# A change to a kernel

A Trainium2 kernel in raw Bass. Each change is traced through the code before it is run; then its result is given, and at the end why.

## The inputs

The reference program's inputs, by name, type and shape:

~~~text
L0_attn_x: float32 [8, 512, 128]
L0_attn_W_q: float32 [128, 128]
L0_attn_W_dkv: float32 [128, 32]
L0_attn_W_uk: float32 [32, 128]
L0_attn_W_uv: float32 [32, 128]
L0_attn_W_o: float32 [128, 128]
L0_attn_ln_gamma: float32 [32]
L0_attn_ln_beta: float32 [32]
L0_ffn_router_weight: float32 [32, 128]
L0_ffn_router_bias: float32 [32]
L0_ffn_gate_w: float32 [32, 64, 128]
L0_ffn_up_w: float32 [32, 64, 128]
L0_ffn_down_w: float32 [32, 128, 64]
L0_ffn_shared_gate_w: float32 [128, 128]
L0_ffn_shared_up_w: float32 [128, 128]
L0_ffn_shared_down_w: float32 [128, 128]
L1_attn_w_ln1: float32 [128]
L1_attn_w_ln2: float32 [128]
L1_attn_W_qkvz: float32 [128, 3072]
L1_attn_W_ba: float32 [128, 16]
L1_attn_conv_w: float32 [2048, 4]
L1_attn_dt_bias: float32 [8]
L1_attn_A_log: float32 [8]
L1_attn_gate_norm_w: float32 [128]
L1_attn_W_out: float32 [1024, 128]
L1_attn_W_router: float32 [128, 8]
L1_attn_W_gate_e: float32 [8, 128, 64]
L1_attn_W_up_e: float32 [8, 128, 64]
L1_attn_W_down_e: float32 [8, 64, 128]
L1_ffn_w_router: float32 [128, 8]
L1_ffn_w1: float32 [8, 128, 512]
L1_ffn_b1: float32 [8, 512]
L1_ffn_w2: float32 [8, 512, 128]
L1_ffn_b2: float32 [8, 128]
~~~

## The kernel

This version passes the check below. Parts that the changes do not touch are left out, as marked.

~~~python
from contextlib import ExitStack
import numpy as np
import concourse.bass as bass
from concourse import mybir
F32 = mybir.dt.float32
BF16 = mybir.dt.bfloat16
ALU = mybir.AluOpType
ACT = mybir.ActivationFunctionType
AX = mybir.AxisListType.X
P = 128
LOOPS = 8
B, S, D = 8, 512, 128
NT = S // P
NH, HD = 16, 8
NP = NH // 2
# ... lines 16 to 19 left out
HK, HV = 4, 8
NQKV = 2 * HK + HV
E1, I1 = 8, 64
PR1 = E1 * I1 // P
EF, IF = 8, 512
# ... lines 25 to 34 left out
WEIGHTS = {
# ... lines 36 to 43 left out
    "ln1": ([D, 1], F32), "ln2": ([D, 1], F32), "Wqkvz": ([D, (NQKV + HV) * P], F32), "Wba": ([D, 2 * HV], F32),
    "convw": ([P, NQKV, 4], F32), "dtb": ([P, HV], F32), "alog": ([P, HV], F32), "gnw": ([P, 1], F32),
    "Wout": ([P, HV, D], F32), "r1": ([D, E1], F32), "ge1": ([D, PR1, P], F32), "ue1": ([D, PR1, P], F32),
# ... lines 47 to 59 stand in the diff
class Signal:
    def __init__(self, name, sem, per, base=0):
        self.name, self.sem, self.per, self.base, self.n = name, sem, per, base, 0
    def at(self, b, n, ahead=0):
        return self.sem, b * self.per + (n + self.base + ahead * self.per)
# ... lines 65 to 74 left out
def schedule_l0():
    order, n = [("gu", 0)], 0
# ... lines 77 to 100 left out
BS = 32
NB = P // BS
# ... lines 103 to 106 left out
def schedule_l1():
    made = [0, 0]
    def ffn(n):
        steps = []
        for _ in range(n):
# ... lines 112 to 120 left out
    order = [("qkv", 0), ("fh", 0), ("gelu", 0), ("gg",), ("fh", 1), ("gelu", 1), ("taps", 0), ("qkv", 2), ("gc",), ("silu", 0)]
    order += [("fo", 0), ("fo", 1), ("taps", 2), ("qkv", 4), ("silu", 2), ("taps", 4), ("ssq", 0), ("qkv", 6), ("silu", 4)]
    order += [("taps", 6), ("ssq", 2), ("qkv", 8), ("silu", 6), ("ssq", 4), ("ssq", 6), ("scan", 0), ("stat",), ("scan", 1), ("gam",)]
    order += [("fh", 2), ("qkv", 10), ("prep", 0), ("gelu", 2), ("prep", 1), ("fo", 2), ("fh", 3), ("prep", 2), ("gelu", 3), ("fo", 3)]
    order += [("fh", 4), ("prep", 3), ("gelu", 4), ("rr",), ("facc", 0), ("fh", 5), ("gelu", 5), ("fo", 4), ("taps", 8), ("fh", 6)]
    order += [("fo", 5), ("gelu", 6), ("fh", 7), ("fo", 6), ("gelu", 7), ("taps", 10), ("silu", 8), ("qkv", 12), ("fo", 7), ("taps", 12)]
    order += [("silu", 10), ("qkv", 14), ("taps", 14), ("cz", 0), ("cz", 1), ("silu", 12), ("silu", 14), ("sz", 0), ("sz", 1)]
    order += [("fh", 8), ("gelu", 8), ("sub", 0)]
# ... lines 129 to 143 stand in the diff
    order += [("moe1", 0), ("gT",), ("gz",), ("moe1", 1), ("down1", 0), ("gr",), ("moe1", 2), ("gzT",), ("down1", 1), ("gfe",)]
    order += [("moe1", 3), ("gba",), ("down1", 2), ("gab",), ("gpick",), ("moe1_last",)]
    assert made == [EF * FC, EF * FC], made
    return order
def build(nc, x_in, w_last, out, weights, scratch, per, sizes):
# ... lines 149 to 152 left out
    with ExitStack() as ctx:
        def sb(name, shape, dt=F32):
            return ctx.enter_context(nc.sbuf_tensor(name, shape, dt))
# ... lines 156 to 162 left out
        W = {n: sb("w_" + n, shape, dt) for n, (shape, dt) in WEIGHTS.items() if n not in FIRST}
        bank = [ctx.enter_context(nc.psum_tensor(f"bank{i}", [P, 512], F32)) for i in range(8)]
# ... lines 165 to 169 left out
        at = [0]
        def cut(shape, dt=F32, parts=P):
            n = int(np.prod(shape))
            words = n if dt == F32 else n // 2
            a = arena[0:parts, at[0]:at[0] + words]
            at[0] += words
            assert at[0] <= ARENA, at
            if dt != F32:
                a = a.bitcast(dt)
            if len(shape) == 4:
                a = a.rearrange("p (a b c d) -> p a b c d", a=shape[0], b=shape[1], c=shape[2])
            if len(shape) == 2:
                a = a.rearrange("p (a b) -> p a b", a=shape[0])
            if len(shape) == 3:
                a = a.rearrange("p (a b c) -> p a b c", a=shape[0], b=shape[1])
            return a
# ... lines 186 to 219 left out
        at[0] = l0_end - 10 * S
        SG = cut([2, S]); HDT = cut([2, S])
        assert at[0] <= l0_end
        at[0] = 0
# ... lines 224 to 228 left out
        wfT = cut([S], parts=EF)
# ... lines 230 to 232 left out
        XT = cut([NT, HV, P]); NTr = cut([NT, HV, P]); QKD = cut([NT, HV, P])
# ... lines 234 to 241 left out
        prod = cut([16 * 16])
        kd = cut([HV, P]); vb = cut([HV, P]); sz01 = cut([2, HV, P]); oo = cut([HV, P]); coreT = cut([HV, P])
        sz = lambda c: (sz01, sz23)[c // 2][:, c % 2]
        GH = cut([2, S]); facc = cut([NT, D])
        SQ = vb.rearrange("p (u a) b -> p u (a b)", u=2)
        here = at[0]
# ... lines 248 to 256 stand in the diff
        hT, hbuf = qkT[:, 0, :], zz
        SG1, HDT1, HID1 = CV, coreT.rearrange("p (u a) b -> p u (a b)", u=2), GH
        wr = lf; wt1 = wfT
        names = """x_in d_mid d_x1 d_w0 d_w1 d_ws d_wb0 d_wb1 d_wb2 d_wb3 d_wb4 d_wb5 d_wb6 d_gs d_gr d_n d_blk d_xs d_xt d_xu a_xr g_init weights_a weights_m weights_b setup_v setup_a out_ready out_dma
            v_link v_tlink v_flink v_var g_rstd v_xn p_xnT a_xnT p_q p_lat v_q v_k v_lat p_latT v_latT p_k p_v a_v
            v_lvar g_lrstd a_lexp v_lsfc v_w0 p_w0T v_wt v_qs3 v_ks3 d_scrq d_scrk d_q d_k
            p_gate p_up a_sg v_t v_hid p_down p_max v_max v_nm p_mT v_nmt v_nm3 d_scrm d_m d_m2
# ... lines 264 to 270 stand in the diff
        s = {n: sig(n) for n in names}
        reuse = [n for n in names if n[:2] in ("p_", "a_", "v_", "g_") and n != "g_init"]
        s.update({n: sig(n, reuse[i] if i < len(reuse) else None) for i, n in enumerate(late_names)})
        L0, L1 = schedule_l0(), schedule_l1()
        ticks = []
        def wait_alone(engine, sem, value):
            engine.wait_ge(sem, value)
            engine.tensor_tensor(tick[:, len(ticks) % 96:len(ticks) % 96 + 1], nhalf[:, 0:1], nhalf[:, 0:1], ALU.add)
            ticks.append(engine)
        nothing = lambda *a: None
# ... lines 281 to 293 left out
        block = ctx.enter_context(nc.Block())
        @block.sync
        def _(sp_):
# ... lines 297 to 322 left out
            def scratch_in(b, k):
                if k:
                    sp_.wait_ge(*s["p_score"].at(b, 12 * NQ))
                for name, scr, dst, kinds in (("q", scrq, QS, QSPLIT), ("k", scrk, KS, KSPLIT)):
                    if name == "k":
                        sp_.wait_ge(*s["d_scrk"].at(b, 32, k))
                    for hh in range(2):
                        for t, kind in enumerate(kinds):
                            rows = 64 * hh + HD * t
                            part = bass.AP(tensor=scr.tensor, offset=kind * P * S + hh * HD * S,
                                           ap=[[S, HD], [2 * HD * S, NP], [1, S]])
                            sp_.dma_start(dst[rows:rows + HD, :, :], part).then_inc(*s["d_" + name].up16)
            sp_.wait_ge(s["g_init"].sem, 3)
            ahead_of_loop(scratch_out, first_weights, scratch_in)
            with sp_.Fori(0, LOOPS) as b:
# ... lines 338 to 344 left out
                for half, landed in enumerate(("d_m", "d_m2")):
                    rows, np0 = slice(32 * half, 32 * half + 32), NP // 2 * half
                    sp_.wait_ge(*s["v_nm3"].at(b, half + 1))
                    sp_.dma_start(scrm[:, rows, :].rearrange("s p n -> p s n"), nm3[rows]).then_inc(*s["d_scrm"].up16)
# ... lines 349 to 370 left out
            with sp_.Fori(0, LOOPS) as b:
# ... lines 372 to 374 left out
                def blocks(t, k, pairs):
# ... lines 376 to 385 left out
                for pair in range(2):
                    sp_.wait_ge(*s["v_prep"].at(b, 4 * pair + 4))
# ... lines 388 to 390 left out
                sp_.wait_ge(*s["d_n"].at(b, 2 * NB * 16))
# ... lines 392 to 394 left out
                sp_.wait_ge(*s["v_sub"].at(b, 1))
                sp_.dma_start(scrx, Xs.rearrange("p a b -> p (a b)")).then_inc(*s["d_xs"].up16)
                sp_.wait_ge(*s["d_xs"].at(b, 16))
                for k in range(NB):
                    for dst, offset, count in blocks(XT, k, [(0, 1)]):
                        sp_.dma_start(dst, scratch_blocks(scrx, offset, count)).then_inc(*s["d_xt"].up16)
                for k in range(NB):
                    for dst, offset, count in blocks(XT, k, [(1, 1)]):
                        sp_.dma_start(dst, scratch_blocks(scrx, offset, count)).then_inc(*s["d_xu"].up16)
# ... lines 404 to 416 left out
        def _(pe):
# ... lines 418 to 420 left out
            def tr(dst, src, k=P):
                return nc.tensor.transpose(dst, src, W["ident"][0:k, 0:k])
# ... lines 423 to 465 left out
            with pe.Fori(0, LOOPS) as b:
                met = {}
                def need(name, n):
                    if met.get(name, 0) < n:
                        pe.wait_ge(*s[name].at(b, n))
                        met[name] = n
                def after(name, n, i):
# ... lines 473 to 494 left out
                def smax(n):
# ... lines 496 to 503 left out
                    mm(bk[:, 0:w], QS[o:o + KROWS, h // 2, qt * P:(qt + 1) * P], KS[o:o + KROWS, h // 2, 0:w],
                       start=True, stop=True, tile_position=(o, 0)).then_inc(*s["p_max"].up)
                def maxrows(half):
                    pe.wait_ge(*s["v_nm"].at(b, half + 1))
                    bk = after("v_max", 32 * half + 31, 0)
                    tr(bk[0:32, 0:P], nmx[:, 32 * half:32 * half + 32]).then_inc(*s["p_mT"].up)
# ... lines 510 to 530 left out
                def pv(g):
# ... lines 532 to 535 left out
                    for kt in range(NT):
                        for j in range(4):
                            slot, col = {0: (j % 2, 0), 1: (2 + j % 2, 0), 2: (4, 256 * (j % 2)), 3: (2 + j % 2, 384)}[kt]
                            slot += 5 * (j // 2) + 10 * (g % 2)
                            last = mm(bk[32 * j:32 * j + 32, kt * P:S], V32[:, kt, 4 * g + j, :],
                                      PT[:, slot, col:col + S - kt * P], start=(kt == 0), stop=(kt == NT - 1),
                                      tile_position=(0, 32 * j), skip_group_check=True)
# ... lines 543 to 558 left out
                steps = {"gu": gu, "wbd": wbd, "max": smax, "maxrows": maxrows, "exp": score, "pv": pv, "nd": nd,
# ... lines 560 to 563 left out
            pe.wait_ge(s["weights_b"].sem, 16 * len(LATE))
# ... lines 565 to 588 left out
            def pe_steps(b, late):
                met = {}
                def need(name, n):
                    if met.get(name, 0) < n:
                        pe.wait_ge(*s[name].at(b, n, late))
                        met[name] = n
                def after(name, n, i):
# ... lines 596 to 602 left out
                def gc():
# ... lines 604 to 609 left out
                    tr(bk[0:32, 128:256], g2).then_inc(*s["p_gc"].up)
# ... lines 611 to 635 left out
                def cz(c):
                    for i in range(2):
# ... lines 638 to 640 left out
                        mm(bk[:, :], zT[:, c * P:(c + 1) * P], W["Wqkvz"][:, w:w + 4 * P], start=True, stop=True
                           ).then_inc(*s["p_z"].up)
                def cv(c):
                    if c == 0:
                        need("a_qkv", NQKV)
                    for i in range(2):
                        bk = after(*(("v_o", 2 * c - 1 + i) if c else ("a_sz", 2 * NT - 1 + i)), 4 + i)
# ... lines 648 to 689 stand in the diff
                            bk = after("v_S", 2 * (c - 1) + i + 1, i)
                            for kh in range(2):
# ... lines 692 to 694 left out
                def so1(c):
# ... lines 696 to 702 left out
                def kt(c):
                    if c < NT - 1:
                        bk = after(*(("a_gh", 20), ("v_kd", 2), ("a_ct", 2))[c], 7)
                        for h in range(HK):
                            last = tr(bk[:, h * P:(h + 1) * P], qkT[:, HK + h, c * P:(c + 1) * P])
                        last.then_inc(*s["p_kt"].up)
                def sdl(c):
                    rhs = R if c else vb
# ... lines 711 to 717 stand in the diff
                                      start=True, stop=True)
                        last.then_inc(*s["p_dl"].up)
                def ss(c):
                    if c < NT - 1:
                        for i in range(2):
                            need("v_kd", 2 * c + i + 1)
# ... lines 724 to 728 left out
                def so2(c):
# ... lines 730 to 736 left out
                def ct(c):
# ... lines 738 to 745 left out
                def swo(c):
                    pe.wait_ge(*s["a_ct"].at(b, 2 * c + 2, late))
                    bk = bank[6]
                    for h in range(HV):
                        last = mm(bk[:, 0:P], coreT[:, h, :], W["Wout"][:, h, :], start=(h == 0), stop=(h == HV - 1))
                    last.then_inc(*s["p_wout"].up)
                def ffn_hid(f):
                    e, k = f // FC, f % FC
# ... lines 754 to 760 stand in the diff
                        pe.wait_ge(*s[f"d_w{e % 2}"].at(b, 16 * (e // 2 + 1), late))
                    mm(bank[HBANK[f]][:, :], wring[:, e % 2, k * P:(k + 1) * P], xn1T, start=True, stop=True
                       ).then_inc(*s["p_fh"].up)
                def ffn_out(f):
# ... lines 765 to 771 stand in the diff
                                  wring[:, e % 2, FC * P + k * D:FC * P + (k + 1) * D],
                                  start=(k == 0 and t == 0), stop=(k == FC - 1), skip_group_check=True)
                    last.then_inc(*s["p_fo"].up)
                def h2():
                    bk = after("a_u", 2 * NT - 1, 0)
# ... lines 777 to 802 left out
                def moe1(p):
                    bk = after(*((("v_lm1", 1), ("a_gh", EF * FC))[p] if p < 2 else ("a_sg1", p - 1)), 1 + p % 2)
                    mm(bk[:, :], W["ge1"][:, p, :], hT, start=True, stop=True).then_inc(*s["p_gate1"].up)
                    bk = after(*((("v_fo", 28), ("v_fo", 32))[p] if p < 2 else ("v_hid1", 2 * p - 3)), 5 - 2 * (p % 2))
                    mm(bk[:, :], W["ue1"][:, p, :], hT, start=True, stop=True).then_inc(*s["p_up1"].up)
# ... lines 808 to 810 left out
                    mm(bk[:, :], W["sel1"][:, p, :], W96b[:, :], start=True, stop=True).then_inc(*s["p_wb1"].up)
# ... lines 812 to 817 left out
            def first_part(b, k):
                pe.wait_ge(*s["v_hid1"].at(b, 0, k))
                pe.wait_ge(*s["v_zT"].at(b, 1, k))
                steps = pe_steps(b, k)
                for step in L1[:turn]:
                    steps.get(step[0], nothing)(*step[1:])
            def second_part(b, k):
                steps = pe_steps(b, k)
# ... lines 826 to 833 left out
        def _(act):
            fn = nc.scalar.activation
# ... lines 836 to 839 left out
            fn(neg_a[:, :], W["alog"][:], ACT.Exp).then_inc(s["setup_a"].sem, 1)
            act.wait_ge(s["setup_v"].sem, 2)
            def fT(b, k):
                act.wait_ge(*s["p_xnT"].at(b, 1, k))
                fn(xnT, bank[4][:, :], ACT.Copy).then_inc(*s["a_xnT"].up)
            def flatT(b, k):
                act.wait_ge(*s["v_lat"].at(b, 1, k))
                fn(sc0.rearrange("p a b -> p (a b)"), bank[5][:, 128:256], ACT.Exp, scale=-1.0).then_inc(*s["a_lexp"].up)
            ahead_of_loop(fT, flatT)
            with act.Fori(0, LOOPS) as b:
                act.wait_ge(*s["v_x1"].at(b, 0))
                fn(xr[:, :, :], x[:, :, :], ACT.Copy).then_inc(*s["a_xr"].up)
# ... lines 852 to 856 left out
                def gu(p):
# ... lines 858 to 860 left out
                    fn(SG[:, p % 2, :], bank[1][:, :], ACT.Silu).then_inc(*s["a_sg"].up)
                def expo(g, i):
# ... lines 863 to 868 left out
                    fn(PT[:, slot, col:col + w], bank[SBANK[n % 4]][:, 0:w], ACT.Exp, scale=float(HD) ** -0.5).then_inc(*s["a_p"].up)
                steps = {"gu": gu, "exp": expo, "fT": lambda: fT(b, 1), "flatT": lambda: flatT(b, 1)}
                for step in L0:
                    steps.get(step[0], nothing)(*step[1:])
            act.wait_ge(s["weights_b"].sem, 16 * len(LATE))
            act.wait_ge(*s["v_x1"].at(LOOPS, 0))
            def gT(b, k):
                act.wait_ge(*s["p_xn1T"].at(b, 1, k))
                fn(xn1T, bank[0][:, :], ACT.Copy).then_inc(*s["a_xn1T"].up)
            def gfe(b, k):
                act.wait_ge(*s["v_lm"].at(b, 1, k))
                fn(lf, lf, ACT.Exp).then_inc(*s["a_fe"].up)
            def gab(b, k):
                act.wait_ge(*s["v_ab"].at(b, 1, k))
                fn(ba, bank[0][:, 0:64].rearrange("p (t n) -> p t n", t=NT), ACT.Exp, scale=-1.0).then_inc(*s["a_eb"].up)
                fn(sp, sp, ACT.Exp, scale=-1.0).then_inc(*s["a_eab"].up)
                act.wait_ge(*s["a_eab"].at(b, 1, k))
                fn(sp, sp, ACT.Ln, bias=1.0).then_inc(*s["a_sp"].up)
            def act_steps(b, late):
                def qkv(m0):
                    for m in (m0, m0 + 1):
                        act.wait_ge(*s["p_qkv"].at(b, m + 1, late))
                        if m >= 4:
                            act.wait_ge(*s["a_qkv"].at(b, m - 3, late))
                        fn(CV[:, m % 4, :], bank[2 + m % 4][:, :], ACT.Copy, scale=W["convw"][:, m, 3:4]
                           ).then_inc(*s["a_cv"].up)
                def silu(m0):
                    for m in (m0, m0 + 1):
                        act.wait_ge(*s["v_cv"].at(b, m + 1, late))
                        dst = qkT[:, m, :] if m < 2 * HK else vT[:, m - 2 * HK, :]
                        fn(dst, CV[:, m % 4, :], ACT.Silu).then_inc(*s["a_qkv"].up)
                    for m in (m0, m0 + 1) if m0 < 2 * HK else ():
                        act.wait_ge(*s["a_qkv"].at(b, m + 1, late))
                        if m >= 2:
                            act.wait_ge(*s["p_ss"].at(b, m - 1, late))
                        fn(SQ[:, m % 2, :], qkT[:, m, :], ACT.Square).then_inc(*s["a_sq"].up)
                def gam():
                    act.wait_ge(*s["v_gT"].at(b, 1, late))
                    fn(eG.rearrange("p a b c -> p (a b c)"), bank[0][:, 0:96], ACT.Exp).then_inc(*s["a_eG"].up)
                    for i in range(2 * NT):
                        act.wait_ge(*s["v_scan"].at(b, i + 1, late))
                        fn(Gam[:, i, :], Gam[:, i, :], ACT.Exp).then_inc(*s["a_gam"].up)
                def cz(c):
                    if c == 2:
                        act.wait_ge(*s["d_xs"].at(b, 16, late))
                    for i in range(2):
                        act.wait_ge(*s["p_z"].at(b, 2 * c + i + 1, late))
                        fn(sz(c)[:, 4 * i:4 * i + 4, :].rearrange("p a b -> p (a b)"), bank[ZBANK[c] + i][:, :], ACT.Silu
                           ).then_inc(*s["a_sz"].up)
                def cv(c):
# ... lines 919 to 924 left out
                    for i in range(2):
                        act.wait_ge(*s["p_vt"].at(b, 2 * c + i + 1, late))
                        for kh in range(2):
                            last = fn(vb[:, 4 * i + 2 * kh:4 * i + 2 * kh + 2, :].rearrange("p a b -> p (a b)"),
# ... lines 929 to 943 stand in the diff
                            act.wait_ge(*s["p_o1"].at(b, 2 * (c - 1) + i + 1, late))
                            for j in range(4):
                                h = 4 * i + j
                                last = fn(o1s[:, h, :], bank[4 + i][:, j * P:(j + 1) * P], ACT.Copy,
                                          scale=eG[:, 0, c, h:h + 1])
                            last.then_inc(*s["a_o1"].up)
                def sdl(c):
# ... lines 951 to 956 left out
                def ct(c):
# ... lines 958 to 971 left out
                def h4():
                    act.wait_ge(*s["v_lm1"].at(b, 1, late))
                    fn(lf, lf, ACT.Exp).then_inc(*s["a_fe1"].up)
                def moe1(p):
# ... lines 976 to 978 left out
                    fn(SG1[:, p % 2, :], bank[1 + p % 2][:, :], ACT.Silu).then_inc(*s["a_sg1"].up)
# ... lines 980 to 983 left out
            def first_part(b, k):
                act.wait_ge(*s["v_hid1"].at(b, 0, k))
                steps = act_steps(b, k)
                for step in L1[:turn]:
                    steps.get(step[0], nothing)(*step[1:])
            def second_part(b, k):
                steps = act_steps(b, k)
# ... lines 991 to 998 left out
        def _(pool):
            tt = nc.gpsimd.tensor_tensor
# ... lines 1001 to 1007 left out
            def powers(b, k):
                pool.wait_ge(*s["v_var"].at(b, 1, k))
                tt(rstd[:, :], var4[:, :], nhalf[:, 0:NT], ALU.pow).then_inc(*s["g_rstd"].up)
                pool.wait_ge(*s["v_lvar"].at(b, 1, k))
                tt(rstd2, var42, nhalf[:, 0:NT], ALU.pow).then_inc(*s["g_lrstd"].up)
# ... lines 1013 to 1015 left out
            pool.wait_ge(s["weights_b"].sem, 16 * len(LATE))
            pool.wait_ge(*s["v_x1"].at(LOOPS, 0))
            def gn(b, k):
                pool.wait_ge(*s["v_var1"].at(b, 1, k))
                tt(rstd[:, :], var4[:, :], nhalf[:, 0:NT], ALU.pow).then_inc(*s["g_rstd1"].up)
            def gx(b, k):
                pool.wait_ge(*s["v_ms1"].at(b, 1, k))
                tt(rz, ssq, nhalf[:, 0:NT], ALU.pow).then_inc(*s["g_rz"].up)
            ahead_of_loop(gn, gx)
            with pool.Fori(0, LOOPS) as b:
                def rr_():
                    pool.wait_ge(*s["v_sse"].at(b, 1))
                    tt(rr.rearrange("p a b -> p (a b)"), sse.rearrange("p a b -> p (a b)"), nhalf[:, 0:32], ALU.pow
                       ).then_inc(*s["g_rr"].up)
                def gam():
                    pool.wait_ge(*s["v_st"].at(b, 1))
                    for i in range(2 * NT):
                        pool.wait_ge(*s["a_gam"].at(b, i + 1))
# ... lines 1034 to 1049 stand in the diff
                    for i in range(2):
                        pool.wait_ge(*s["v_o"].at(b, 2 * c + i + 1))
                        part = oo[:, 4 * i:4 * i + 4, :]
                        tt(core[:, 4 * i:4 * i + 4, :], part, part, ALU.mult).then_inc(*s["g_so"].up)
                def nrm1(c):
                    pool.wait_ge(*s["v_sr"].at(b, c + 1))
                    tt(rc8, so8, nhalf[:, 0:8], ALU.pow).then_inc(*s["g_rc"].up)
# ... lines 1057 to 1063 stand in the diff
        @block.vector
        def _(dve):
            v = nc.vector
# ... lines 1067 to 1097 left out
            def pick(link, k, topk, padded, n, res):
# ... lines 1099 to 1140 left out
                v.tensor_scalar(latT, bank[4][0:LAT, :], W["gam"][:, 0:1], W["bet"][:, 0:1], ALU.mult, ALU.add
                                ).then_inc(*s["v_latT"].up)
# ... lines 1143 to 1190 left out
            def dve_steps(b, k):
# ... lines 1192 to 1219 left out
                def maxrows(half):
                    rows = slice(32 * half, 32 * half + 32)
                    dve.wait_ge(*s["p_mT"].at(b, half + 1, k))
                    v.tensor_copy(nmt[rows], bank[0][0:32, 0:P]).then_inc(*s["v_nmt"].up)
                    dve.wait_ge(*s["v_nmt"].at(b, half + 1, k))
                    split3(link, nmt[rows], nmr[rows], nm3[rows]).then_inc(*s["v_nm3"].up)
# ... lines 1226 to 1244 left out
            def first_part(b, k):
                steps = dve_steps(b, k)
                for step in L0[:turn]:
                    steps.get(step[0], nothing)(*step[1:])
            def second_part(b, k):
                steps = dve_steps(b, k)
# ... lines 1251 to 1257 left out
            dve.wait_ge(s["weights_b"].sem, 16 * len(LATE))
# ... lines 1259 to 1315 left out
            def dve_steps(b, late, links):
# ... lines 1317 to 1325 left out
                def gcT():
                    dve.wait_ge(*s["p_gc"].at(b, 1, late))
                    v.tensor_copy(gT[:, 1:P], bank[0][0:NT * HV, 129:256]).then_inc(*s["v_gT"].up)
                def wfT_():
                    dve.wait_ge(*s["p_wfT"].at(b, 1, late))
                    v.tensor_copy(wfT, bank[0][0:EF, :]).then_inc(*s["v_wfT"].up)
                def taps(m0):
                    for k in (1, 2, 3):
                        for m in (m0, m0 + 1):
# ... lines 1335 to 1338 left out
                            cv = CV[:, m % 4, :]
# ... lines 1340 to 1342 left out
                            ins.then_inc(*(s["v_tap"] if k < 3 else s["v_cv"]).up)
# ... lines 1344 to 1348 left out
                        v.tensor_tensor_scan(Gam[:, i, :], Gam[:, i, :], W["floor"][:], 0.0, ALU.add, ALU.max
                                             ).then_inc(*s["v_scan"].up)
# ... lines 1351 to 1361 left out
                def stat2():
# ... lines 1363 to 1368 left out
                    v.tensor_tensor(rn, sse[:, :, HK:2 * HK], rr[:, :, HK:2 * HK], ALU.mult).then_inc(*s["v_st"].up)
                def prep(c):
                    for i in range(2):
# ... lines 1372 to 1378 left out
                        last.then_inc(*s["v_prep"].up)
                def sub(i):
# ... lines 1381 to 1384 left out
                    for k in range(*SUBS[i]):
                        n, m = k + 1, BS - 1 - k
                        pr = prod[:, 0:n * m].rearrange("p (a b) -> p a b", a=n)
                        link(v.tensor_tensor(pr, Xs[:, 0:n, k:k + 1].broadcast_to((P, n, m)),
                                             M[:, k:k + 1, n:BS].broadcast_to((P, n, m)), ALU.mult))
                        last = v.tensor_tensor(Xs[:, 0:n, n:BS], Xs[:, 0:n, n:BS], pr, ALU.add)
                        if k < BS - 2:
# ... lines 1392 to 1409 stand in the diff
                            dve.wait_ge(*s["p_w"].at(b, 2 * (c - 1) + i + 1, late))
                            dve.wait_ge(*s["a_vb"].at(b, 2 * c + i + 1, late))
# ... lines 1412 to 1417 left out
                def kt(c):
                    if c < NT - 1:
# ... lines 1420 to 1422 left out
                        for i in range(2):
                            ks = bank[7][:, i * 2 * P:(i + 1) * 2 * P].rearrange("p (k n) -> p k n", k=2)
                            la = v8(lamD[:, c, 4 * i:4 * i + 4]).unsqueeze(3).broadcast_to((P, 2, 2, P))
                            v.tensor_tensor(kd[:, 4 * i:4 * i + 4, :].rearrange("p (k r) n -> p k r n", k=2),
                                            ks.unsqueeze(2).broadcast_to((P, 2, 2, P)), la, ALU.mult).then_inc(*s["v_kd"].up)
                def ss(c):
# ... lines 1429 to 1441 left out
                def so2(c):
                    for i in range(2):
                        dve.wait_ge(*s["p_o2"].at(b, 2 * c + i + 1, late))
                        dst = oo[:, 4 * i:4 * i + 4, :].rearrange("p a b -> p (a b)")
                        if c:
                            dve.wait_ge(*s["a_o1"].at(b, 2 * (c - 1) + i + 1, late))
                            v.tensor_tensor(dst, o1s[:, 4 * i:4 * i + 4, :].rearrange("p a b -> p (a b)"),
                                            bank[4 + i][:, :], ALU.subtract).then_inc(*s["v_o"].up)
                        else:
                            v.tensor_scalar(dst, bank[4 + i][:, :], -1.0, None, ALU.mult).then_inc(*s["v_o"].up)
                def nrm1(c):
# ... lines 1453 to 1459 left out
                def nrm2(c, half):
                    if half == 0:
                        dve.wait_ge(*s["g_rc"].at(b, c + 1, late))
                        link(v.tensor_tensor(v8(rc8), v8(rc8), pairs(rqs[:, c, :]), ALU.mult))
                        dve.wait_ge(*s["a_sz"].at(b, 2 * c + 2, late))
# ... lines 1465 to 1471 left out
                def swo(c):
                    dve.wait_ge(*s["p_wout"].at(b, c + 1, late))
                    v.tensor_tensor(zz[:, c, :], xn1[:, c, :], bank[6][:, 0:P], ALU.add).then_inc(*s["v_h"].up)
                def accumulate(e):
                    dve.wait_ge(*s["p_fo"].at(b, FC * e + FC, late))
                    dve.wait_ge(*(s["v_fo"].at(b, 4 * e, late) if e else s["out_dma"].at(b, 0, late)))
                    if e > 5:
                        dve.wait_ge(*s["v_mid"].at(b, 1, late))
                    for t in range(NT):
                        ps = bank[OBANK[e]][:, t * P:(t + 1) * P]
                        if e == 0:
                            v.tensor_scalar(facc[:, t, :], ps, wf[:, t, 0:1], None, ALU.mult).then_inc(*s["v_fo"].up)
                        else:
                            v.scalar_tensor_tensor(out=facc[:, t, :], in0=ps, scalar=wf[:, t, e:e + 1],
                                                   in1=facc[:, t, :], op0=ALU.mult, op1=ALU.add).then_inc(*s["v_fo"].up)
                def h1():
                    dve.wait_ge(*s["v_h"].at(b, NT, late))
                    link(v.tensor_tensor(x1[:, :, :], x1[:, :, :], zz, ALU.add))
                    dve.wait_ge(*s["v_fo"].at(b, 24, late))
# ... lines 1491 to 1528 left out
                def moe1_last():
                    dve.wait_ge(*s["p_down1"].at(b, PR1, late))
                    dve.wait_ge(*s["v_fo"].at(b, 4 * EF, late))
# ... lines 1532 to 1538 stand in the diff
                         "gpick": lambda: gpick(b, late + 1)}
            turn = L1.index(("sub", 3)) + 1
            def first_part(b, k):
                steps = dve_steps(b, k, "v_link1")
                for step in L1[:turn]:
                    steps.get(step[0], nothing)(*step[1:])
            def second_part(b, k):
                steps = dve_steps(b, k, "v_tlink1")
                for step in L1[turn:]:
                    steps.get(step[0], nothing)(*step[1:])
            ahead_of_loop(gn, gx, gz, gr, gzT, gfe, gab, gpick, first_part)
            with dve.Fori(0, LOOPS - 1) as b:
                second_part(b, 0)
                first_part(b, 1)
# ... lines 1553 to 1559 stand in the diff
    half = HD // 2
    inv = (1.0 / 10000.0 ** (np.arange(half, dtype=np.float32) / half)).astype(np.float32)
    ang = np.arange(S, dtype=np.float32)[None, :] * inv[d % half][:, None]
# ... lines 1563 to 1575 left out
    def sel(experts, pairs):
        a = np.zeros((96, pairs, P))
        for e in range(experts):
            for part in range(3):
                a[32 * part + e, e // 2, (e % 2) * 64:(e % 2) * 64 + 64] = 1.0
# ... lines 1581 to 1587 stand in the diff
    return c
def lay_out(a):
    perm = np.arange(D).reshape(NH, 2, HD // 2)[:, ::-1].reshape(D)
    rows = lambda v, n=P: np.broadcast_to(v[None, :], (n, v.shape[0]))
# ... lines 1592 to 1650 left out
~~~

## The check

Each version is built for the chip and then run in the instruction-level simulator with its race detector on. The run must end, and the outputs must be finite and agree with the reference within bounds. A version can fail by a data race, a semaphore race, a deadlock, NaN or inf, wrong values, a read of memory that it has not written, or a refusal by the build. The simulator fills memory that was never written with NaN and refuses most reads of bytes that still belong to an earlier tile.

## Change 1, to the kernel above

~~~diff
--- before.py
+++ after.py
@@ -47,13 +47,12 @@
     "de1": ([P, PR1, D], F32), "sel1": ([96, PR1, P], BF16), "rf": ([D, EF], F32),
     "b1": ([P, EF * FC], F32), "b2": ([EF, D], F32),
     "upto": ([P, P], F32), "after": ([P, P], F32), "ones": ([P, P], F32),
-    "blk": ([P, P], F32), "floor": ([P, 4 * P], F32), "pick": ([P, 2, 32], F32),
+    "floor": ([P, 4 * P], F32), "pick": ([P, 2, 32], F32),
 }
 FIRST = ("Wq", "Wqr", "Wdkv", "Wuk", "Wukr", "Wuv", "Wo", "gam", "bet", "rw0", "rb0", "cos", "sin", "maskq", "maskt", "grank",
          "gate0", "up0", "down0", "sg", "su", "sd", "pick")
 MIDDLE = ("gate0", "up0", "down0", "sg", "su", "sd", "pick")
-LATE = ("Wqkvz", "Wba", "convw", "r1", "ge1", "ue1", "de1", "sel1", "rf", "b1", "b2", "upto", "after", "ones", "blk",
-        "floor")
+LATE = ("Wqkvz", "Wba", "convw", "r1", "ge1", "ue1", "de1", "sel1", "rf", "b1", "b2", "upto", "after", "ones", "floor")
 EARLY = tuple(n for n in WEIGHTS if n not in MIDDLE + LATE)
 FRONT = """v_var g_rstd v_xn p_xnT a_xnT p_q v_q p_lat v_lvar g_lrstd v_lat a_lexp v_lsfc p_latT v_latT p_k v_k p_v
     v_qs3 v_ks3 d_scrq d_scrk d_q d_k v_w0 p_w0T v_wt v_flink p_v""".split()
@@ -129,15 +128,15 @@
     made[:] = 9, 8
     order += ffn(3) + [("sub", 1), ("facc", 1)] + ffn(3) + [("sub", 2), ("facc", 2)] + ffn(3)
     order += [("sub", 3), ("cz", 2), ("cz", 3), ("facc", 3), ("stat2",)] + ffn(2) + ffn_rest() + [("sz", 2), ("sz", 3), ("facc", 4)]
-    steps = lambda c, *sts: [("inv", c, half, st) for st in sts for half in range(2)] if c < NT else []
-    order += steps(0, 0, 1, 2, 3) + [("cv", 0), ("wfT",)]
+    inv = lambda c, step: [("inv", c, step)] if c < NT else []
+    order += [("tr", 0)] + inv(0, 0) + [("cv", 0)] + inv(0, 1) + [("wfT",)]
     for c in range(NT):
         last = c - 1
-        order += [("sw", c)] + ([("nrm2", last, 0)] if c else []) + steps(c, 4) + [("so1", c), ("kt", c)] + steps(c, 5)
-        order += ([("nrm2", last, 1)] if c else []) + [("sdl", c)] + steps(c + 1, 0) + [("ss", c)]
-        order += ([("ct", last)] if c else []) + steps(c + 1, 1) + [("so2", c), ("nrm0", c)] + steps(c + 1, 2) + [("nrm1", c)]
+        order += [("sw", c)] + ([("nrm2", last, 0)] if c else []) + inv(c, 2) + [("so1", c), ("kt", c)] + inv(c, 3)
+        order += ([("nrm2", last, 1)] if c else []) + ([("tr", c + 1)] if c < NT - 1 else []) + [("sdl", c)] + inv(c + 1, 0) + [("ss", c)]
+        order += ([("ct", last)] if c else []) + [("so2", c), ("nrm0", c)] + inv(c + 1, 1) + [("nrm1", c)]
         if c < NT - 1:
-            order += ([("swo", last)] if c else []) + [("cv", c + 1)] + steps(c + 1, 3)
+            order += ([("swo", last)] if c else []) + [("cv", c + 1)]
     order += [("swo", NT - 2)]
     order += ffn(4) + [("nrm2", NT - 1, 0), ("nrm2", NT - 1, 1)] + ffn(1) + [("ct", NT - 1), ("facc", 5)] + ffn(1) + [("swo", NT - 1), ("h1",)] + ffn(3)
     order += [("h2",), ("facc", 6), ("h3",)] + ffn(1) + [("h4",), ("gn",)] + ffn(2) + ffn_rest() + [("h5",), ("facc", 7), ("gx",)]
@@ -248,9 +247,7 @@
         CV = cut([4, S])
         end = at[0]
         at[0] = here
-        L64 = [cut([4, P]) for _ in range(2)]
-        X = [cut([4 * P]) for _ in range(2)]
-        A = [cut([4 * P]) for _ in range(2)]
+        XA = cut([NT, HV, 2 * BS]); Y32 = cut([HV, BS]); Y64 = cut([HV, 2 * BS])
         core = junk
         l1_end = max(end, at[0])
         assert max(l0_end, l1_end) <= ARENA, (l0_end, l1_end)
@@ -264,7 +261,7 @@
             p_score a_p p_o v_os p_nd v_att p_acc v_x1""".split()
         late_names = """v_var1 g_rstd1 v_xn1 v_ms1 g_rz v_z p_xn1T a_xn1T p_zT v_zT p_ba a_eb v_ab a_eab a_sp v_g p_gc a_eG v_gT
             p_rf v_lm a_fe v_wf v_glink p_wfT v_wfT p_qkv a_cv v_tap v_cv a_qkv a_sq p_ss v_sse g_rr v_st v_scan a_gam g_gam p_kk v_prep
-            v_sub p_z a_sz p_vt a_vb p_inv0 p_inv1 v_inv0 v_inv1 a_inv0 a_inv1 g_L
+            v_sub p_z a_sz p_vt a_vb p_inv v_inv a_inv v_tr g_z
             p_w v_R p_o1 a_o1 p_kt v_kd p_dl a_u p_o2 v_o p_s v_S g_so v_so v_sr g_rc v_core p_ct a_ct p_wout
             v_h v_ms2 g_rz2 v_h2 p_hT v_hT p_r1 v_lm1 a_fe1 v_w1r p_w1T v_w96b
             p_gate1 p_up1 p_wb1 a_sg1 v_hid1 p_down1 p_fh a_gh p_fo v_fo v_mid v_link1 v_tlink1""".split()
@@ -648,42 +645,48 @@
                         for h in range(4):
                             last = tr(bk[:, h * P:(h + 1) * P], vT[:, 4 * i + h, c * P:(c + 1) * P])
                         last.then_inc(*s["p_vt"].up)
-                def inv(c, half, st):
-                    a, v, up = f"a_inv{half}", f"v_inv{half}", s[f"p_inv{half}"]
+                def inv(c, step):
                     a0, v0 = INV_A * c, INV_V * c
-                    hs = [4 * half + j for j in range(4)]
-                    c4 = [slice(j * P, (j + 1) * P) for j in range(4)]
-                    q4 = [slice(j * 64, (j + 1) * 64) for j in range(4)]
-                    bk = bank[2 + half]
-                    if st == 0:
+                    blocks = [(h, g, 2 * BS * g) for h in range(HV) for g in range(2)]
+                    if step == 0:
                         need("d_xt" if c < 2 else "d_xu", 16 * NB)
-                        need(*((v, v0) if c else ("v_fo", 12 + 4 * half)))
-                        for j, h in enumerate(hs):
-                            last = tr(bk[:, c4[j]], XT[:, c, h, :])
-                    elif st == 1:
-                        need("g_L", 2 * c + half + 1)
-                        need(a, a0 + 1)
-                        for j, h in enumerate(hs):
-                            last = mm(bk[:, c4[j]], L64[half][:, j, :], X[half][:, c4[j]], start=True, stop=True)
-                    elif st == 2:
-                        need(a, a0 + 2)
-                        for j, h in enumerate(hs):
-                            last = mm(bk[:, c4[j]], A[half][:, c4[j]], XT[:, c, h, :], start=True, stop=True)
-                    elif st == 3:
-                        need(v, v0 + 2)
-                        for j, h in enumerate(hs):
-                            last = tr(bk[:, c4[j]], XT[:, c, h, :])
-                    elif st == 4:
-                        need(a, a0 + 3)
-                        for j, h in enumerate(hs):
-                            last = mm(bk[:, q4[j]], NTr[0:64, c, h, :], X[half][0:64, q4[j]], start=True, stop=True,
-                                      tile_position=(0, 0))
+                        need("v_tr", 3 * c + 2)
+                        need(*(("a_inv", a0) if c else ("v_fo", 16)))
+                        if c:
+                            need("v_inv", v0)
+                        for h, g, o in blocks:
+                            if h + g == 0:
+                                mm(bank[2][:, 0:BS], NTr[0:BS, c, 0, :], XA[0:BS, c, 0, 0:BS], start=True, stop=True)
+                                continue
+                            last = mm(bank[2 + g][o + BS:o + 2 * BS, BS * h:BS * h + BS], NTr[o:o + BS, c, h, o + BS:o + 2 * BS],
+                                      XA[o:o + BS, c, h, 0:BS], start=True, stop=True, tile_position=(o, o + BS))
+                    elif step == 1:
+                        need("a_inv", a0 + 2)
+                        for h, g, o in blocks:
+                            if h + g == 0:
+                                mm(bank[2][:, HV * BS:(HV + 1) * BS], Y32[BS:2 * BS, 0:4, :].rearrange("p a b -> p (a b)"),
+                                   XT[BS:2 * BS, c, 0, BS:2 * BS], start=True, stop=True, tile_position=(BS, 0))
+                                continue
+                            last = mm(bank[2 + g][o:o + BS, (HV + h) * BS:(HV + h + 1) * BS], Y32[o + BS:o + 2 * BS, h, :],
+                                      XT[o + BS:o + 2 * BS, c, h, o + BS:o + 2 * BS], start=True, stop=True, tile_position=(o + BS, o))
+                    elif step == 2:
+                        need("g_z", 1)
+                        need("v_tr", 3 * c + 3)
+                        need("v_inv", v0 + 2)
+                        mm(bank[2][:, 0:64], NTr[0:64, c, 0, :], XA[0:64, c, 0, :], start=True, stop=True, tile_position=(0, 0))
+                        for h in range(1, HV):
+                            last = mm(bank[2][64:P, 64 * h:64 * h + 64], NTr[0:64, c, h, 64:P], XA[0:64, c, h, :],
+                                      start=True, stop=True, tile_position=(0, 64))
                     else:
-                        need(a, a0 + 4)
-                        for j, h in enumerate(hs):
-                            last = mm(bk[:, q4[j]], A[half][64:P, j * 64:j * 64 + P], XT[64:P, c, h, 64:P], start=True, stop=True,
-                                      tile_position=(64, 0))
-                    last.then_inc(*up.up)
+                        need("a_inv", a0 + 4)
+                        mm(bank[3][:, 0:64], Y64[64:P, 0:2, :].rearrange("p a b -> p (a b)"), XT[64:P, c, 0, 64:P],
+                           start=True, stop=True, tile_position=(64, 0))
+                        for h in range(1, HV):
+                            last = mm(bank[3 - h // 4][0:64, 64 * h:64 * h + 64], Y64[64:P, h, :], XT[64:P, c, h, 64:P],
+                                      start=True, stop=True, tile_position=(64, 0))
+                            if h == 3:
+                                last.then_inc(*s["p_inv"].up)
+                    last.then_inc(*s["p_inv"].up)
                 def sw(c):
                     if c:
                         for i in range(2):
@@ -711,7 +714,7 @@
                     for i in range(2):
                         if c == 0:
                             need("a_vb", i + 1)
-                        need(f"v_inv{i}", INV_V * (c + 1))
+                        need("v_inv", INV_V * c + 3 + i)
                         bk = after(*(("v_R", 2 * (c - 1) + i + 1) if c else (("v_wfT", 1), ("a_sz", 6))[i]), i)
                         for j in range(4):
                             last = mm(bk[:, j * P:(j + 1) * P], XT[:, c, 4 * i + j, :], rhs[:, 4 * i + j, :],
@@ -754,7 +757,7 @@
                     if f == 1:
                         pe.wait_ge(*s["out_ready"].at(b, 0, late))
                     elif f == 20:
-                        need("v_inv0", INV_V * NT)
+                        need("v_inv", INV_V * NT)
                     elif f:
                         need("a_gh", f)
                     if k == 0:
@@ -765,7 +768,7 @@
                     e, k = f // FC, f % FC
                     pe.wait_ge(*s["a_gh"].at(b, f + 1, late))
                     if k == 0 and e:
-                        need(*(("v_fo", 4), ("a_sz", 3), ("a_sz", 4), ("v_fo", 8), ("v_inv1", INV_V * NT), ("v_o", 2 * NT),
+                        need(*(("v_fo", 4), ("a_sz", 3), ("a_sz", 4), ("v_fo", 8), ("v_inv", INV_V * NT), ("v_o", 2 * NT),
                                ("v_fo", 24))[e - 1])
                     for t in range(NT):
                         last = mm(bank[OBANK[e]][:, t * P:(t + 1) * P], GH[:, f % 2, t * P:(t + 1) * P],
@@ -929,15 +932,19 @@
                                       bank[4 + i][:, kh * 2 * P:(kh + 1) * 2 * P], ACT.Copy,
                                       scale=rn[:, c, 2 * i + kh:2 * i + kh + 1])
                         last.then_inc(*s["a_vb"].up)
-                def inv(c, half, st):
-                    p0, up, bk = INV_P * c, s[f"a_inv{half}"], bank[2 + half]
-                    quad = bk[:, :].rearrange("p (a b) -> p a b", a=4)[0:64, :, 0:64]
-                    todo = {0: (X[half], bk[:, :]), 1: (A[half], bk[:, :]),
-                            3: (X[half][0:64, 0:256].rearrange("p (a b) -> p a b", a=4), quad),
-                            4: (A[half][64:P, 0:256], bk[64:P, 0:256])}
-                    if st in todo:
-                        act.wait_ge(*s[f"p_inv{half}"].at(b, p0 + st + 1, late))
-                        fn(*todo[st], ACT.Copy).then_inc(*up.up)
+                def inv(c, step):
+                    cols = lambda g, k: bank[2 + g][:, HV * BS * k:HV * BS * (k + 1)].rearrange("p (a b) -> p a b", a=HV)
+                    if step < 3:
+                        act.wait_ge(*s["p_inv"].at(b, INV_P * c + step + 1, late))
+                    if step == 0:
+                        for g in range(2):
+                            rows = slice(2 * BS * g + BS, 2 * BS * g + 2 * BS)
+                            fn(Y32[rows], cols(g, 0)[rows], ACT.Copy).then_inc(*s["a_inv"].up)
+                    elif step == 1:
+                        rows, right = slice(2 * BS, 3 * BS), slice(3 * BS, 4 * BS)
+                        fn(XT[rows, c, :, right], cols(1, 1)[rows], ACT.Copy).then_inc(*s["a_inv"].up)
+                    elif step == 2:
+                        fn(Y64[64:P].rearrange("p a b -> p (a b)"), bank[2][64:P, :], ACT.Copy).then_inc(*s["a_inv"].up)
                 def so1(c):
                     if c:
                         for i in range(2):
@@ -1034,16 +1041,11 @@
                         g4 = Gam[:, i, :].rearrange("p (a b) -> p a b", a=4)
                         scale = nlam[:, i // 2, 4 * (i % 2):4 * (i % 2) + 4].unsqueeze(2).broadcast_to((P, 4, P))
                         tt(g4, g4, scale, ALU.mult).then_inc(*s["g_gam"].up)
-                def inv(c, half, st):
-                    if st == 0:
-                        pool.wait_ge(*s["v_prep"].at(b, 2 * c + half + 1))
-                        if c == 0:
-                            pool.wait_ge(*s["v_cv"].at(b, NQKV))
-                            pool.wait_ge(*s["a_qkv"].at(b, NQKV))
-                        else:
-                            pool.wait_ge(*s[f"p_inv{half}"].at(b, INV_P * (c - 1) + 2))
-                        tt(L64[half], NTr[:, c, 4 * half:4 * half + 4, :], W["blk"][:].unsqueeze(1).broadcast_to((P, 4, P)),
-                           ALU.mult).then_inc(*s["g_L"].up)
+                def zeros(c):
+                    if c == 0:
+                        pool.wait_ge(*s["v_cv"].at(b, NQKV))
+                        wait_alone(pool, *s["a_qkv"].at(b, NQKV))
+                        nc.gpsimd.memset(XA[0:BS, :, :, BS:2 * BS].rearrange("p c h n -> p (c h) n"), 0.0).then_inc(*s["g_z"].up)
                 def nrm0(c):
                     if c:
                         pool.wait_ge(*s["p_ct"].at(b, 2 * c))
@@ -1057,7 +1059,7 @@
                 def h1():
                     pool.wait_ge(*s["v_ms2"].at(b, 1))
                     tt(rz, ssq, nhalf[:, 0:NT], ALU.pow).then_inc(*s["g_rz2"].up)
-                steps = {"rr": rr_, "gam": gam, "inv": inv, "nrm0": nrm0, "nrm1": nrm1, "h1": h1,
+                steps = {"rr": rr_, "gam": gam, "tr": zeros, "nrm0": nrm0, "nrm1": nrm1, "h1": h1,
                          "gn": lambda: gn(b, 1), "gx": lambda: gx(b, 1)}
                 for step in L1:
                     steps.get(step[0], nothing)(*step[1:])
@@ -1392,18 +1394,25 @@
                             link(last)
                     if i == len(SUBS) - 1:
                         last.then_inc(*s["v_sub"].up)
-                def inv(c, half, st):
-                    p0, up, bk = INV_P * c, s[f"v_inv{half}"], bank[2 + half]
-                    dst = XT[:, c, 4 * half:4 * half + 4, :]
-                    four = bk[:, :].rearrange("p (a b) -> p a b", a=4)
-                    if st == 2:
-                        dve.wait_ge(*s[f"p_inv{half}"].at(b, p0 + 3, late))
-                        for lo in (0, 64):
-                            rows, cols = slice(lo, lo + 32), slice(lo + 32, lo + 64)
-                            v.tensor_copy(dst[rows, :, cols], four[rows, :, cols]).then_inc(*up.up)
-                    elif st == 5:
-                        dve.wait_ge(*s[f"p_inv{half}"].at(b, p0 + 6, late))
-                        v.tensor_copy(dst[0:64, :, 64:P], bk[0:64, 0:256].rearrange("p (a b) -> p a b", a=4)).then_inc(*up.up)
+                def blocks_turned(c):
+                    dve.wait_ge(*s["d_xt" if c < 2 else "d_xu"].at(b, 16 * NB, late))
+                    if c == 0:
+                        dve.wait_ge(*s["a_qkv"].at(b, NQKV, late))
+                    for k in (0, 2, 1):
+                        rows, cols = slice(BS * k, BS * k + BS), slice(BS * (k % 2), BS * (k % 2) + BS)
+                        v.transpose(XA[rows, c, :, cols], XT[rows, c, :, BS * k:BS * k + BS]).then_inc(*s["v_tr"].up)
+                def inv(c, step):
+                    up = s["v_inv"]
+                    if step == 1:
+                        dve.wait_ge(*s["p_inv"].at(b, INV_P * c + 2, late))
+                        block = bank[2][0:BS, HV * BS:2 * HV * BS].rearrange("p (a b) -> p a b", a=HV)
+                        v.transpose(XA[BS:2 * BS, c, :, 0:BS], block).then_inc(*up.up)
+                        v.tensor_copy(XT[0:BS, c, :, BS:2 * BS], block).then_inc(*up.up)
+                    elif step == 3:
+                        for i in range(2):
+                            dve.wait_ge(*s["p_inv"].at(b, INV_P * c + 4 + i, late))
+                            v.tensor_copy(XT[0:64, c, 4 * i:4 * i + 4, 64:P],
+                                          bank[3 - i][0:64, 256 * i:256 * i + 256].rearrange("p (a b) -> p a b", a=4)).then_inc(*up.up)
                 def sw(c):
                     if c:
                         for i in range(2):
@@ -1532,7 +1541,7 @@
                     v.tensor_tensor(facc, facc, bank[7][:, :].rearrange("p (t d) -> p t d", t=NT), ALU.add
                                     ).then_inc(*s["out_ready"].up)
                 return {"taps": taps, "gg": gc, "gc": gcT, "wfT": wfT_, "scan": scan, "stat": stat, "stat2": stat2, "prep": prep,
-                         "sub": sub, "inv": inv, "sw": sw, "kt": kt, "ss": ss, "so2": so2, "nrm1": nrm1, "nrm2": nrm2, "swo": swo,
+                         "sub": sub, "tr": blocks_turned, "inv": inv, "sw": sw, "kt": kt, "ss": ss, "so2": so2, "nrm1": nrm1, "nrm2": nrm2, "swo": swo,
                          "facc": accumulate, "h1": h1, "h2": h2, "h3": h3, "h4": h4, "h5": h5, "moe1": moe1,
                          "moe1_last": moe1_last, "gn": lambda: gn(b, late + 1), "gx": lambda: gx(b, late + 1), "gz": lambda: gz(b, late + 1),
                          "gr": lambda: gr(b, late + 1), "gzT": lambda: gzT(b, late + 1), "gfe": lambda: gfe(b, late + 1), "gab": lambda: gab(b, late + 1),
@@ -1553,7 +1562,7 @@
             out_of_loop(second_part, LOOPS - 1)
         for name, g in signals.items():
             sizes[name] = g.n
-INV_P, INV_V, INV_A = 6, 3, 4
+INV_P, INV_V, INV_A = 5, 4, 4
 def constants():
     c = {}
     d = np.arange(P) % HD
@@ -1581,7 +1590,6 @@
         return a
     c["sel1"] = sel(E1, PR1)
     c["upto"], c["after"], c["ones"] = (i <= j), (i > j), np.ones((P, P))
-    c["blk"] = (i // 64 == j // 64) & (i // BS != j // BS)
     c["floor"] = np.tile(np.where(i == j, 0.0, NEG), 4)
     k, m = np.arange(P)[:, None], np.arange(32)[None, :]
     c["pick"] = np.stack([k == 32 * (m // HD) + m % HD, k == 32 * (m // HD) + HD], 1)
~~~

### Trace

1. Hunks in diff order.
 - `WEIGHTS`, `LATE` and `constants()` lose `blk`.
 - `schedule_l1`: six stages by two halves become `tr(c)` plus `inv(c, 0..3)`.
 - Arena: `L64`, `X`, `A` become `XA`, `Y32`, `Y64`, aliasing `CV`.
 - Signals: seven names go; `p_inv v_inv a_inv v_tr g_z` arrive.
 - PE `inv`: banks 2 and 3, 32-row and 64-row tiles. `sdl`, `ffn_hid` and `ffn_out` wait on `v_inv`.
 - ACT `inv`: fills `Y32`, one block of `XT`, and `Y64`.
 - Pool: `zeros` replaces the mask product.
 - DVE: `blocks_turned` and a new `inv`.
 - `INV_P, INV_V, INV_A = 5, 4, 4`.

2. Space. Old temporaries took 2·512·3 = 3072 words from `here`. New ones take XA 4·8·64 = 2048, Y32 256, Y64 512: 2816 in all. Nothing grows. `CV` is 4·512 = 2048 words from the same `here`, so XA lies exactly on CV, and Y32 and Y64 lie past it, where `A` was.

3. Counts per chunk. PE increments once in each of steps 0, 1 and 2, and twice in step 3 (`if h == 3`, then the final `last`): 5. ACT: two in step 0, one in step 1, one in step 2: 4. DVE: two in step 1, two in step 3: 4. `v_tr`: 3 per chunk. For c=0, DVE waits for p_inv 2, then 4 and 5; for c=2, 12, 14 and 15; for c=3, 17, 19 and 20. ACT at c=3 waits for 16, 17, 18. All match, and `v_inv` ends at 16 = `INV_V * NT`.

4. Algebra. `NTr[k, m]` is the transpose of N. Step 0, g=0 gives N10·X00 at partitions 32:64, from `NTr[0:32, …, 32:64]` and `XA[0:32, …, 0:32]`, the turned block 0. For g=1, o=64: `NTr[64:96, …, 96:128]` with `XA[64:96, …, 0:32]`, which k=2 filled. Step 1 forms YᵀX11ᵀ, which is the upper-right block of XT. DVE copies it to `XT[0:32, …, 32:64]` and its transpose to `XA[32:64, …, 0:32]`; ACT copies the g=1 block to `XT[64:96, …, 96:128]`. Step 2 multiplies by the 64-wide X: X00, zeros, X10, X11. Step 3 yields `XT[0:64, …, 64:128]`. The old mask kept the same blocks, and no sign changes.

5. Head 0 is special. Could its wide output (128 partitions) damage another head? Step 0 writes bank 2 columns 0:32; head 1 starts at 32. Step 1 uses `Y32[32:64, 0:4, :]`, 128 columns, so partitions 0:32 are head 0, in columns 256:288. Step 2 uses columns 0:64. Step 3 uses `Y64[64:P, 0:2, :]`, so partitions 0:64 are head 0. In every step head 0 owns its columns, and all matmuls have `start=True`, so no partial sum depends on bits that another start clears.

6. Initialised bytes. Y32 is read only at partitions 32:64 and 96:128, both filled by ACT. Y64 is read at 64:128, filled over all 512 columns. XA[0:64] consists of turned block 0, the memset, turned block 1 and the DVE transpose. PSUM reads: bank 2 partitions 32:64 and bank 3 96:128, columns 0:256; bank 2 0:32 and bank 3 64:96, columns 256:512; bank 2 64:128 in full; then bank 3 0:64 columns 0:256 and bank 2 0:64 columns 256:512. Heads 0 to 7 cover each range.

7. Does PE read NTr without `v_prep`, whose Pool wait was removed? Step 0 waits for `v_tr` and `d_xt`; those DMAs follow `d_xs`, which follows `v_sub`, and all four `prep` steps precede the `sub` steps in the queue. Sync also waited for `v_prep` at 4 and 8. For c≥2 `d_xu` comes after the same `d_xs`. Ordered. The next round's `prep` writes NTr only after DVE has waited for p_inv 20.

8. XA over CV. ACT reads CV in `silu` and increments `a_qkv`; DVE taps precede that through `v_cv`. `blocks_turned(0)` waits for `a_qkv` NQKV. Pool waits for both `v_cv` and `a_qkv` before the memset. The memset covers rows 0:32, columns 32:64, disjoint from every DVE write. PE takes it through `need("g_z", 1)`. Later `SG1` or `CV` writes by ACT come after its own p_inv 18 wait, when the last reads of XA (step 2, c=3) are complete.

9. Bank collisions. In step 1 ACT reads bank 3 and DVE reads bank 2. PE step 2 writes bank 2 only after `v_inv` v0+2; ACT had left bank 2 by a_inv a0+2, and bank 3 is untouched. Step 3 writes banks 3 and 2 after a0+4, which on ACT's strict FIFO follows the bank 3 read. While PE writes heads 4 to 7 in bank 2, DVE reads bank 3. Step 0 of the next chunk waits for v_inv v0 and a_inv a0. At c=0, `v_fo` 16 is at least as strong as both former waits.

10. Row tiles. The Trainium skill's PSUM page warns that different row tiles must not write one bank and quadrant at once. Step 0: bank 2 uses row 0, bank 3 row 64. Step 1: row 32 against row 96, again in separate banks. Steps 2 and 3 use one row tile each. Between steps stands an evacuation wait. One increment on the last matmul is sound: the TensorE page says matmuls complete in program order.

11. WAR on Y32 and Y64. ACT's next step 0 waits for p_inv 5(c+1)+1, after PE step 1 of c; step 2 follows PE step 3 likewise. `sdl` waits for 4c+3 or 4c+4; those copies come after PE consumed a0+4, so the ACT-written block is also in place.

12. Deadlock. PE at c=0: inv0, cv, inv1, then sw and inv2. ACT keeps that order. DVE `tr(0)` needs only DMA and `a_qkv`. `tr(c+1)` precedes `sdl` and waits for DMA alone; `d_xu` is issued with no wait after `d_xt`. Pool reaches `zeros` without needing `inv`. At c=1, DVE's `inv(2, 1)` needs PE past `so2(1)`, which needs nothing later from DVE. No cycle shows.

13. Operand legality. `v.transpose` takes [32, 8, 32] fp32, source quadrant 0 in PSUM for one of them, destination quadrant 1 in SBUF. The skill describes DVE transpose as independent 32×32 blocks, which is what eight heads of 32 columns need. The skill does not say how a three-dimensional pattern or a PSUM source is accepted. Tile starts are 0/32/64/96 and match their operands. The memset pattern merges c (stride 512) with h (stride 64) legally.

14. Semaphore sharing. Late names after the inverse lie past the end of `reuse`; in the inverse, `v_x1` now pairs with `v_inv` instead of `p_inv1`. The base of `v_inv` comes from the paired signal, and each engine waits for `v_x1` of the last loop before late work. The signal helper is left out; no printed line breaks this. `wait_alone` adds one Pool tick, and its column is used modulo 96 by build-time index.

15. Weighing. No printed line gives an unordered access or a wrong count. The riskiest new access is XA on CV's bytes, closed by the `a_qkv` NQKV waits on DVE and Pool. What remains is builder acceptance of the block transpose and the changed semaphore pairing. The forecast is a pass.

Verdict before the run: it passes the check (chance of passing: 77 in 100).

### Result

The version passed the check. It also gave the right result on a Trainium2 chip.

## Why change 1 passed

A near version failed with a data race:

~~~text
PsumBankConflict: PSUM bank conflict (core 0): DVE READ(bank3) and the earlier PE WRITE(bank3) both use PSUM bank 3, partitions 0-31, and nothing orders them: the earlier instruction is PE instruction #3484 and engine DVE is only synchronized with PE instructions through #3480.
Prior Instruction I-1808 :  PE Matmult out=[dt.float32@bank3_set+448:[[512, 64], [1, 64]]] in=[dt.float32@arena_set+2629368:[[41016, 64], [1, 64]], dt.float32@arena_set+2665720:[[41016, 64], [1, 64]]] start_tensor_calc=True stop_tensor_calc=True tile_size=(64, 64) tile_position=(64, 0)  update:S[p_acc]++1
[cut]
~~~

From that version to this one:

~~~diff
--- before.py
+++ after.py
@@ -683,5 +683,5 @@
                            start=True, stop=True, tile_position=(64, 0))
                         for h in range(1, HV):
-                            last = mm(bank[3][0:64, 64 * h:64 * h + 64], Y64[64:P, h, :], XT[64:P, c, h, 64:P],
+                            last = mm(bank[3 - h // 4][0:64, 64 * h:64 * h + 64], Y64[64:P, h, :], XT[64:P, c, h, 64:P],
                                       start=True, stop=True, tile_position=(64, 0))
                             if h == 3:
@@ -758,5 +758,5 @@
                         pe.wait_ge(*s["out_ready"].at(b, 0, late))
                     elif f == 20:
-                        need("a_inv", INV_A * NT)
+                        need("v_inv", INV_V * NT)
                     elif f:
                         need("a_gh", f)
@@ -1413,5 +1413,5 @@
                             dve.wait_ge(*s["p_inv"].at(b, INV_P * c + 4 + i, late))
                             v.tensor_copy(XT[0:64, c, 4 * i:4 * i + 4, 64:P],
-                                          bank[3][0:64, 256 * i:256 * i + 256].rearrange("p (a b) -> p a b", a=4)).then_inc(*up.up)
+                                          bank[3 - i][0:64, 256 * i:256 * i + 256].rearrange("p (a b) -> p a b", a=4)).then_inc(*up.up)
                 def sw(c):
                     if c:
~~~

The tightest place is the last stage of `inv`. PE increments `p_inv` after head 3 (`if h == 3`), and that increment releases DVE's copy of heads 0 to 3 while PE goes on to heads 4 to 7. The two overlap by design, so they must not share a bank. `bank[3 - h // 4]` puts heads 0 to 3 in bank 3 and heads 4 to 7 in bank 2, and DVE reads `bank[3 - i]` to match.

The near version kept all eight heads in bank 3. Its DVE wait at `INV_P * c + 4` covered only the first half. The message names a DVE read of bank 3 against a PE write at `bank3_set+448`; 448 = 64·7 is head 7. The columns are disjoint, yet the conflict stands. The PSUM page states the rule: two engines must not access one bank and 32-partition quadrant at once, even at different columns. The message applies it to partitions 0-31.

DVE now also reads bank 2 last, so `ffn_hid` at f = 20 asks for `need("v_inv", INV_V * NT)`, that is 16, which `sdl` of the last chunk has already waited for. The near version's `a_inv` count alone would not cover that read. Which bank `HBANK[20]` names is not printed, and that pairing alone was not run.

The trace in hindsight. The forecast was right. Step 9 decided it: "While PE writes heads 4 to 7 in bank 2, DVE reads bank 3" is exactly the separation that the near version lacked. Recounted, 3072 and 2816 words, 5, 4 and 4 increments per chunk, and the waits 17, 19, 20 and 16 to 18 hold.

Step 14 says "each engine waits for `v_x1` of the last loop". The printed lines show that wait only on ACT and Pool; for the others, and for the signal pairing, it rests on left-out lines. Step 12's absence of a cycle was partly a judgement. Step 9 did not follow the changed wait at f = 20.

The runs settle the doubts about the block transpose being accepted, including its PSUM source, and about the changed semaphore pairing.

To carry over. When a PSUM stage is split so that one engine drains the first half while PE fills the second, check that the halves lie in different banks or different 32-partition quadrants (disjoint columns are not enough), and that the next user of each bank waits for the engine that now reads it last.
